# A change to a kernel

A Trainium2 kernel in Tile. Each change is traced through the code before it is run; then its result is given, and at the end why.

## The inputs

From the reference program:

~~~python
kernel_name = 'mk_gnn_resnorm_d4_gnn_r16_0c8bf1'
~~~

The reference program's inputs, by name, type and shape:

~~~text
x: float32 [6250, 256]
src: int32 [106250]
dst: int32 [106250]
edge_weight: float32 [106250]
L0_gnn_weight: float32 [256, 256]
L0_gnn_attn_l: float32 [4, 64]
L0_gnn_attn_r: float32 [4, 64]
L1_gnn_W: float32 [256, 256]
L2_gnn_W1: float32 [256, 256]
L2_gnn_b1: float32 [256]
L2_gnn_W2: float32 [256, 256]
L2_gnn_b2: float32 [256]
L3_gnn_W: float32 [256, 256]
~~~

## The kernel

This version passes the check below. Parts that the changes do not touch are left out, as marked.

~~~python
from contextlib import ExitStack
from itertools import chain
import concourse.bass as bass
import concourse.tile as tile
from concourse import mybir
from concourse.bass import ds
from concourse.masks import make_identity
from concourse._compat import with_exitstack
F32 = mybir.dt.float32
BF = mybir.dt.bfloat16
I32 = mybir.dt.int32
F16 = mybir.dt.float16
U16 = mybir.dt.uint16
AF = mybir.ActivationFunctionType
OP = mybir.AluOpType
# ... lines 16 to 18 left out
PSUM = bass.MemoryType.PSUM
DRAM = bass.MemoryType.DRAM
P = 128
N = 6250
D = 256
E = 106250
NB = 49
NP = NB * P
NE = 831
ETAIL = E - (NE - 1) * P
NG = 7
TR = 119
NS = 880
H, DH = 4, 64
GB = 7
EPS = 1e-5
PAD_NODE = 7680
RC = 4
CW = 416
SC = 8
W = 32
# ... lines 40 to 42 left out
GR = 16
NGR = 392
CAP = 3
TS = CAP + 1
NGP = 416
NGT = NGP * TS // P
LX = 4
KW = NB * GR
ST = 42
KC = 5
PC = 4
BC = 5
PARTS = ((0, 10), (10, 20), (20, NB))
MAXC = 255
RING = 12
# ... lines 58 to 63 stand in the diff
ER = 125
EC = 850
class Graph:
    def __init__(self, ctx, tc):
        self.tc, self.nc = tc, tc.nc
        nc = tc.nc
        self.keep = ctx.enter_context(tc.tile_pool(name="base", bufs=1))
        self.dram = ctx.enter_context(tc.tile_pool(name="bram", bufs=1, space=DRAM))
        self.ident = self.keep.tile([P, P], F32, name="ident")
        make_identity(nc, self.ident)
# ... lines 74 to 86 left out
    def load(self, pool, x, src, dst, edge_weight, w0, attn_l, attn_r):
        nc, V, S, SY = self.nc, self.nc.vector, self.nc.scalar, self.nc.sync
        self.big = big = self.keep.tile([P, NB * P // 2], F32, name="big")
# ... lines 90 to 104 left out
        def copy(to, a):
            S.dma_start(to.rearrange("(p e) -> p e", p=ER), a.rearrange("(p e) -> p e", p=ER))
# ... lines 107 to 109 left out
        self.W0 = self.weight(w0, "W0", SY)
        SY.dma_start(X[:, :LX, :], x[:LX * P, :].rearrange("(b p) d -> p b d", p=P))
        self.AL, self.AR = self.bcast(attn_l, "AL", SY), self.bcast(attn_r, "AR", SY)
# ... lines 113 to 121 left out
    def load_late(self, w1, w2a, b2a, w2b, b2b):
        SY = self.nc.sync
        self.W1, self.W2A, self.W2B = (self.weight(w, n, SY) for w, n in
                                       ((w1, "W1"), (w2a, "W2A"), (w2b, "W2B")))
        self.B2A, self.B2B = self.bcast(b2a, "B2A", SY), self.bcast(b2b, "B2B", SY)
def unfit_edges(g, dst, load):
    tc, nc = g.tc, g.nc
    V, S, T, SY, G = nc.vector, nc.scalar, nc.tensor, nc.sync, nc.gpsimd
    bad_i = g.keep.tile([1, 1], I32, name="bad_i")
    with tc.tile_pool(name="chk", bufs=1) as ck, \
            tc.tile_pool(name="psC", bufs=1, space=PSUM) as ps, tc.manual_schedule():
# ... lines 133 to 141 left out
        ends = ck.tile([TR, 2 * NG + 1], F32, name="ends")
# ... lines 143 to 151 left out
        V.tensor_single_scalar(grp, seq, 4, op=OP.arith_shift_right)
# ... lines 153 to 156 left out
        for i, to in enumerate((fi, la)):
# ... lines 158 to 187 left out
        V.reduce_max(most, over, axis=AX.X)
# ... lines 189 to 207 left out
def sorted_edges(ctx, gr, x, src, dst, edge_weight, w0, attn_l, attn_r, w1, w2a, b2a, w2b, b2b, w3,
                 out):
    tc, nc = gr.tc, gr.nc
    V, S, G, T, SY = nc.vector, nc.scalar, nc.gpsimd, nc.tensor, nc.sync
    ident, cols, ones = gr.ident, gr.cols, gr.ones
    gr.load_late(w1, w2a, b2a, w2b, b2b)
    X, W1, W2A, W2B, B2A, B2B = gr.X, gr.W1, gr.W2A, gr.W2B, gr.B2A, gr.B2B
    HP = gr.XP.bitcast(BF).rearrange("p (b j d) -> p b j d", j=3, d=D)
    epad, wpad = gr.epad, gr.wpad
    keep = ctx.enter_context(tc.tile_pool(name="keep", bufs=1))
    dram = ctx.enter_context(tc.tile_pool(name="dram", bufs=1, space=DRAM))
    rows = ctx.enter_context(tc.tile_pool(name="rows", bufs=2))
# ... lines 220 to 228 left out
    cnt_s = keep.tile([P, NB], F32, name="cnt_s")
    dis1 = keep.tile([P, NB], F32, name="dis1")
    dis2 = keep.tile([P, NB], F32, name="dis2")
    dis3 = keep.tile([P, NB], F32, name="dis3")
    ext = dram.tile([LX * P, D + H], F32, name="ext")
    alt = dram.tile([P * NB, H], F32, name="alt")
    tables = [dram.tile([NP, D], F32, name=f"h{i}") for i in range(3)]
    xs = [dram.tile([NP, D], F32, name=f"x{i}") for i in range(3)]
    adj = dram.tile([NB, P, NP], BF, name="adj")
# ... lines 238 to 240 left out
    def turned(psum, xin, tag="tr", bufs=1):
        pt = psum.tile([P, 2, P], F32, name="tr", tag=tag, bufs=bufs)
        for k in range(2):
            T.transpose(pt[:, k, :], xin[:, k * P:(k + 1) * P], ident)
        xT = rows.tile([P, 2, P], F32, name="xT", bufs=3)
        S.copy(xT, pt)
        return xT
    def times(psum, xT, W, tag="mm", bufs=1):
        ph = psum.tile([P, D], F32, name="mm", tag=tag, bufs=bufs)
        for k in range(2):
            T.matmul(ph, xT[:, k, :], W[:, k, :], start=k == 0, stop=k == 1)
        return ph
    def rsqrt_begin(d, shape):
        s = rows.tile(shape, F32, name="rs", bufs=3)
        S.activation(s, d, AF.Sqrt)
        return s
    def rsqrt_end(y, d, s):
# ... lines 258 to 260 left out
        V.tensor_scalar(s, s, -0.5, 1.5, op0=OP.mult, op1=OP.add)
        V.tensor_mul(y, y, s)
    def rsqrt(y, d, shape):
        rsqrt_end(y, d, rsqrt_begin(d, shape))
    def norm_begin(y, n):
        mv = rows.tile([P, n, 2], F32, name="mv", bufs=3)
        for j in range(n):
            st = rows.tile([P, 6], F32, name="st")
            V.bn_stats(st, y[:, j, :])
# ... lines 270 to 276 stand in the diff
        for j in range(n):
            V.tensor_scalar(to[:, j, :], y[:, j, :], mv[:, j, 0:1], rs[:, j:j + 1],
                            op0=OP.subtract, op1=OP.mult)
    def inverse_root(pool, y, d, least):
        mk = pool.tile([P, NB], F32, name="mk")
        dd = pool.tile([P, NB], F32, name="dd")
        V.tensor_single_scalar(mk, d, 0.0, op=OP.is_gt)
# ... lines 284 to 286 left out
    R = GR + 1
    relT = gr.big[:, :NGT * P // 2].bitcast(BF)
    wT = gr.big[:, NGT * P // 2:NGT * P // 2 + NGT * P]
    sel_b = keep.tile([P, 2 * R - 1], BF, name="sel_b")
# ... lines 291 to 294 left out
    def node_sums(pool, ps, tag, pbufs, htag, bufs, weighted, sums):
        half = NGR * TS // 2
        quar = half // 2
        for c in range(2):
            sl = slice(c * half, (c + 1) * half)
            pc = [ps.tile([R, 512], F32, name="pc", tag=tag, bufs=pbufs) for _ in range(2)]
            for r in range(R):
                oh = pool.tile([P, half], F32 if weighted else BF, name="oh", tag=htag, bufs=bufs)
# ... lines 303 to 305 left out
                else:
                    V.tensor_single_scalar(oh, relT[:, sl], float(r - 1), op=OP.is_equal)
                sel = (sel_f if weighted else sel_b)[:, R - 1 - r:2 * R - 1 - r]
                for h in range(2):
                    T.matmul(pc[h][:, :quar], sel, oh[:, h * quar:(h + 1) * quar], start=r == 0,
                             stop=r == R - 1)
                yield
            for h in range(2):
                V.reduce_sum(sums[:, (2 * c + h) * NGR // 4:(2 * c + h + 1) * NGR // 4],
                             pc[h][:, :quar].rearrange("r (g s) -> r g s", s=TS), axis=AX.X)
            yield
    def by_nodes(ps, tag, bufs, sums, cb, cnt):
        pn = ps.tile([NB, P // GR, R], F32, name="pn", tag=tag, bufs=bufs)
        for j in range(P // GR):
            T.transpose(pn[:, j, :], sums[:, j::P // GR], ident[:R, :R])
        V.tensor_copy(cb, pn[:, :, 1:])
        pb = ps.tile([P, NB], F32, name="pb", tag=tag, bufs=bufs)
        T.transpose(pb, cb.rearrange("b j r -> b (j r)"), ident[:NB, :NB])
        V.tensor_copy(cnt, pb)
    def weigh(bg, ps):
        sums = gr.W0.rearrange("p k d -> p (k d)")[:R, :NGR]
        yield from node_sums(bg, ps, "w", 3, "ok", 2, True, sums)
        by_nodes(ps, "w", 3, sums, gr.AL[:NB, :P].rearrange("b (j r) -> b j r", r=GR), cnt_w)
        yield
        V.tensor_scalar_add(cnt_w, cnt_w, 1.0)
        inverse_root(rows, dis2, cnt_w, 1e-34)
        weighed.append(True)
# ... lines 333 to 349 stand in the diff
            for j0 in range(0, n, 6):
                c = min(6, n - j0)
                _, at = nc.values_load_multi_w_load_instructions(
                    starts[0:1, q0 + j0:q0 + j0 + c], engines=[SPE], min_val=0, max_val=E,
                    skip_runtime_bounds_check_because="a count of edges")
# ... lines 355 to 360 stand in the diff
                            op1=OP.add)
            far = bg.tile([ST * CAP, P], F32, name="far", bufs=1)
            V.tensor_scalar(far[:m], rel[:m], float(GR), 1600.0, op0=OP.is_ge, op1=OP.mult)
            si = bg.tile([ST * CAP, 2, P], I32, name="si", bufs=1)
            V.tensor_single_scalar(si[:m, 0, :], st[:m, 1, :], 7, op=OP.arith_shift_right)
            V.tensor_single_scalar(si[:m, 1, :], st[:m, 1, :], P - 1, op=OP.bitwise_and)
            k3 = bg.tile([ST * CAP, 3, P], F32, name="k3", bufs=1)
            V.tensor_add(k3[:m, 2, :], si[:m, 0, :], far[:m])
            V.tensor_scalar(rel[:m], rel[:m], float(GR), None, op0=OP.min)
            V.scalar_tensor_tensor(k3[:m, 0, :], si[:m, 0, :], float(GR), rel[:m], op0=OP.mult,
                                   op1=OP.add)
# ... lines 372 to 436 stand in the diff
                acc = ps.tile([P, D], F32, name="da", bufs=1)
                for k in range(NB):
                    for j in range(3):
                        T.matmul(acc, AT[:, k, :], HP[:, k, j, :], start=k == 0 and j == 0,
                                 stop=k == NB - 1 and j == 2)
                    if k % SB == SB - 1:
# ... lines 443 to 457 stand in the diff
    built = []
    ident_b = keep.tile([P, P], BF, name="ident_b")
    V.tensor_copy(ident_b, ident)
    one_order = tc.manual_schedule()
    with one_order:
        with tc.tile_pool(name="first", bufs=1) as ft, \
                tc.tile_pool(name="work", bufs=2) as wk, \
                tc.tile_pool(name="psA", bufs=1, space=PSUM) as ps:
            used = [NB * D]
            def room(n):
                used[0] += n
                return gr.XP[:, used[0] - n:used[0]]
            g16 = ft.tile([P, NGP], F32, name="g16")
            G.iota(g16, pattern=[[GR, NGP]], base=0, channel_multiplier=0, allow_small_or_imprecise_dtypes=True)
# ... lines 472 to 474 left out
            G.iota(gi, pattern=[[P // TS * GR, NGT]], base=0, channel_multiplier=GR // TS)
# ... lines 476 to 479 left out
            ones_b = ft.tile([P, 1], BF, name="ones_b")
            V.memset(ones_b, 1.0)
            d0c = ft.tile([P, NG], F32, name="d0c")
            V.tensor_copy(d0c, gr.d_t[:, :, 0])
            lt = room(NG * NGP // 2).bitcast(BF).rearrange("p (k g) -> p k g", k=NG)
# ... lines 485 to 518 left out
            def turned_edges(t, f):
# ... lines 520 to 523 left out
                for k0 in range(0, NG, 4):
                    n = min(4, NG - k0)
                    pt = ps.tile([P, 4, P], F32, name="te", tag="et", bufs=2)
# ... lines 527 to 533 left out
            ahead = {}
            def turn(b):
                if b < NB:
                    ahead[b] = turned(ps, X[:, b, :], tag="tr", bufs=2)
            def attend(b):
                turn(b + 1)
                xT = ahead.pop(b)
                pa = pax[:, b, :] if b < LX else pal[:, b - LX, :]
# ... lines 542 to 571 left out
            def turned_slots(t, to):
                for k0 in range(0, NGT, 4):
                    n = min(4, NGT - k0)
                    pt = ps.tile([P, 4, P], F32, name="ts", tag="et", bufs=2)
# ... lines 576 to 618 left out
            row = ft.tile([1, P], F32, name="row")
# ... lines 620 to 638 left out
            def begin(i):
                z = wk.tile([P, GB, H], F32, name="z")
                V.tensor_add(z, lg.pop(i), xg[i][:, :, D:])
                V.scalar_tensor_tensor(z, z, 0.01, z, op0=OP.mult, op1=OP.max)
                m = wk.tile([P, GB], F32, name="m")
                V.reduce_max(m, z, axis=AX.X)
                V.tensor_sub(z, z, m[:, :, None].to_broadcast([P, GB, H]))
                S.activation(z, z, AF.Exp)
                return z, m
            def middle(i, z, m):
                V.reduce_sum(m, z, axis=AX.X)
                V.reciprocal(m, m)
                V.tensor_mul(z, z, m[:, :, None].to_broadcast([P, GB, H]))
                g = xg.pop(i)[:, :, :D].rearrange("p j (h d) -> p j h d", h=H)
                V.tensor_mul(g, g, z[:, :, :, None].to_broadcast([P, GB, H, DH]))
                tm = wk.tile([P, GB, DH], F32, name="tm")
                V.tensor_add(tm, g[:, :, 0, :], g[:, :, 1, :])
                for h in range(2, H):
                    V.tensor_add(tm, tm, g[:, :, h, :])
# ... lines 658 to 664 stand in the diff
                rsqrt_end(rs[:, :, 0], va, s)
                V.scalar_tensor_tensor(sh[:, :, 0], mv[:, :, 0], -1.0, rs[:, :, 0], op0=OP.mult, op1=OP.mult)
                d = dis1[:, i * GB:(i + 1) * GB]
                V.tensor_mul(rs[:, :, 1], rs[:, :, 0], d)
                V.tensor_mul(sh[:, :, 1], sh[:, :, 0], d)
                for j in range(GB):
                    b = i * GB + j
                    h = wk.tile([P, D], F32, name="h0", bufs=4)
                    S.activation(h, X[:, b, :], AF.Identity, bias=sh[:, j, 1:2], scale=rs[:, j, 1:2])
                    SY.dma_start(tables[0][b * P:(b + 1) * P, :], h)
                for j in range(GB):
                    b = i * GB + j
                    S.activation(X[:, b, :], X[:, b, :], AF.Identity, bias=sh[:, j, 0:1],
                                 scale=rs[:, j, 0:1])
                SY.dma_start(xs[0][i * GB * P:(i + 1) * GB * P, :].rearrange("(b p) d -> p b d", p=P),
# ... lines 680 to 684 left out
            last = None
            for i in range(ng):
                if i + 3 < ng:
                    gather_ext(i + 3)
                if i + 2 < ng:
                    gather_alt(i + 2)
                zm = begin(i)
                if last:
# ... lines 693 to 712 stand in the diff
                oh = hot.tile([P, 2 * Q4, W], F32, name="oh", bufs=3)
                V.tensor_tensor(oh[:, :n, :], cols[:, None, :W].to_broadcast([P, n, W]),
                                e_rel[:, t0:t0 + n, None].to_broadcast([P, n, W]), op=OP.is_equal)
                if weighted:
                    V.tensor_mul(oh[:, :n, :], oh[:, :n, :],
                                 e_w[:, t0:t0 + n, None].to_broadcast([P, n, W]))
                oq = hot.tile([P, 2, WQ], F32, name="oq", bufs=3)
                V.tensor_tensor(oq[:, :nq, :], cols[:, None, :WQ].to_broadcast([P, nq, WQ]),
                                q_rel[:, q0:q0 + nq, None].to_broadcast([P, nq, WQ]), op=OP.is_equal)
                return oh, oq
            def aggregate(layer, table, weighted, sides, finish, nb=NB, first=0):
                hots, at, busy, ready = {0: heads(0, weighted)}, None, [], []
# ... lines 725 to 730 stand in the diff
                    for h in range(2):
                        T.matmul(p2[:, h, :], part[:m, h * P:(h + 1) * P], oq[:m, q % 2, :],
                                 start=True, stop=True)
                    reach = min(NB - 1, REACH + min(b for b in range(NB) if q < DONE[b]))
                    assert FIRST[layer] + reach < begun[0], (layer, q)
                    c = at[q % 8]
                    V.tensor_add(ACT_[:, :, ds(c, WQ)], ACT_[:, :, ds(c, WQ)], p2)
                    ready.extend(b for b in range(nb) if DONE[b] == q + 1)
                for q in range(last):
                    if q % 2 == 0 and q + 2 < last:
                        hots[q // 2 + 1] = heads(q + 2, weighted)
                    for s in sides:
                        s[2] += s[1]
# ... lines 744 to 760 stand in the diff
                        g = gat.tile([P, D], F32, name="g")
                        t = q * Q4 + j
                        G.indirect_dma_start(
                            out=g, out_offset=None, in_=table,
                            in_offset=bass.IndirectOffsetOnAxis(ap=e_srci[:, t:t + 1], axis=0))
                        gs.append(g)
                    p1 = ps.tile([P, D], F32, name="agg", bufs=2)
                    for j in (n - 1, *range(n - 1)):
                        T.matmul(p1[j * W:(j + 1) * W, :], hots[q // 2][0][:, q % 2 * Q4 + j, :], gs[j],
                                 start=True, stop=True)
                    part = hot.tile([P, D], F32, name="part")
                    S.copy(part[:n * W, :], p1[:n * W, :])
# ... lines 773 to 789 stand in the diff
            def sums(o, Wt):
                if o % RING == 0 and o:
                    V.tensor_add(slot(o)[:, :, :WQ], slot(o)[:, :, :WQ], ACT_[:, :, RING * P:])
# ... lines 793 to 799 stand in the diff
                o += RING
# ... lines 801 to 895 stand in the diff
                loads = [(k0, c0, min(BC, b1 - c0)) for b0, b1 in PARTS for k0 in range(0, NB, PC)
                         for c0 in range(b0, b1, BC)]
                ads = []
                def load():
                    if loads:
                        k0, c0, m = loads.pop(0)
                        n = min(PC, NB - k0)
                        ad = adp.tile([P, BC, PC * P], BF, name="ad", bufs=4)
                        SY.dma_start(ad[:, :m, :n * P],
                                     adj[c0:c0 + m, :, k0 * P:(k0 + n) * P].rearrange("b p c -> p b c"))
                        ads.append(ad)
                for _ in range(3):
                    load()
                for b0, b1 in PARTS:
                    first, final = b0 == 0, b1 == NB
                    for i, k0 in enumerate(range(0, NB, PC)):
                        n = min(PC, NB - k0)
                        if not first:
                            pre = adp.tile([P, PC, D], F32, name="pre")
                            SY.dma_start(pre[:, :n, :], l3[i].rearrange("p (k d) -> p k d", d=D)[:, :n, :])
                        if final:
                            xr = gr.big[:, i % 3 * PC * D:(i % 3 + 1) * PC * D].rearrange("p (k d) -> p k d", d=D)
                            SY.dma_start(xr[:, :n, :], xs[2][k0 * P:(k0 + n) * P, :].rearrange(
                                "(k p) d -> p k d", p=P))
                            for k in range(n):
                                V.scalar_tensor_tensor(xr[:, k, :], pre[:, k, :], dis3[:, k0 + k:k0 + k + 1],
                                                       xr[:, k, :], op0=OP.mult, op1=OP.add)
                        acc = ps.tile([P, PC, D], F32, name="acc", bufs=2)
                        for b in range(b0, b1):
                            if (b - b0) % BC == 0:
                                ad = ads.pop(0)
                                load()
                            while b not in split or final and len(split) < NB:
                                yield
                            for k in range(n):
                                for j in range(3):
                                    T.matmul(acc[:, k, :], ad[:, (b - b0) % BC, k * P:(k + 1) * P],
                                             HP[:, b, j, :], start=b == b0 and k % 2 == 0 and j == 0,
                                             stop=b == b1 - 1 and j == 2, skip_group_check=True)
                            yield
                        if first:
                            pre = adp.tile([P, PC, D], F32, name="pre")
                            S.copy(pre[:, :n, :], acc[:, :n, :])
                        elif not final:
                            V.tensor_add(pre[:, :n, :], pre[:, :n, :], acc[:, :n, :])
                        if not final:
                            SY.dma_start(l3[i].rearrange("p (k d) -> p k d", d=D)[:, :n, :], pre[:, :n, :])
                            continue
# ... lines 944 to 950 stand in the diff
                                         xr[:, :m, :])
                        if m < n:
                            SY.dma_start(out[full:, :], xr[:N - full, m, :])
            with tc.tile_pool(name="bg", bufs=2) as bg, \
                    tc.tile_pool(name="psC2", bufs=1, space=PSUM) as pb:
# ... lines 956 to 961 stand in the diff
            with tc.tile_pool(name="adp", bufs=2) as adp, \
                    tc.tile_pool(name="psD", bufs=1, space=PSUM) as pd:
                side = dense(adp, pd)
                aggregate(2, tables[2], True, [(side, 1.7)], finish3)
                for _ in side:
                    pass
@with_exitstack
def any_edges(ctx, gr, x, src, dst, edge_weight, w0, attn_l, attn_r, w1, w2a, b2a, w2b, b2b, w3, out):
    tc, nc = gr.tc, gr.nc
    V, S, G, T, SY = nc.vector, nc.scalar, nc.gpsimd, nc.tensor, nc.sync
    keep = ctx.enter_context(tc.tile_pool(name="keep", bufs=1))
    dram = ctx.enter_context(tc.tile_pool(name="dram", bufs=1, space=DRAM))
    rows = ctx.enter_context(tc.tile_pool(name="rows", bufs=3))
    ident, cols = gr.ident, gr.cols
    gr.load_late(w1, w2a, b2a, w2b, b2b)
    X, W0, W1, W2A, W2B, B2A, B2B = gr.X, gr.W0, gr.W1, gr.W2A, gr.W2B, gr.B2A, gr.B2B
    AL, AR = gr.AL, gr.AR
    full = (NB - 1) * P
    W3R = keep.tile([P, 2, D], F32, name="W3R")
    SY.dma_start(W3R, w3.rearrange("(k p) d -> p k d", p=P))
    W3 = keep.tile([P, 2, D], F32, name="W3")
# ... lines 983 to 988 left out
    cnt_s = keep.tile([P, NB], F32, name="cnt_s")
    dis1 = keep.tile([P, NB], F32, name="dis1")
    dis2 = keep.tile([P, NB], F32, name="dis2")
    dis3 = keep.tile([P, NB], F32, name="dis3")
    ext = dram.tile([NP, D + 8], F32, name="ext")
    alt = dram.tile([NP, H], F32, name="alt")
    tables = [dram.tile([NP, D], F32, name=f"h{i}") for i in range(4)]
# ... lines 996 to 1005 left out
    def matmul_rows(psum, xin, W):
        pt = psum.tile([P, 2, P], F32, name="tr")
        for k in range(2):
            T.transpose(pt[:, k, :], xin[:, k * P:(k + 1) * P], ident)
        xT = rows.tile([P, 2, P], F32, name="xT")
        V.tensor_copy(xT, pt)
        ph = psum.tile([P, D], F32, name="mm")
# ... lines 1013 to 1015 left out
    def layernorm(y, b0, n):
        mv = rows.tile([P, n, 2], F32, name="mv", bufs=2)
# ... lines 1018 to 1021 left out
        va = rows.tile([P, n], F32, name="va", bufs=2)
# ... lines 1023 to 1032 left out
    with tc.tile_pool(name="edges", bufs=1) as ed, \
            tc.tile_pool(name="work", bufs=2) as wk, \
            tc.tile_pool(name="psA", bufs=1, space=PSUM) as ps:
        def turned_edges(t, name):
# ... lines 1037 to 1041 left out
            for g in range(NG):
                pt = ps.tile([P, P], F32, name="tr")
# ... lines 1044 to 1053 left out
        for b in range(NB):
            ph = matmul_rows(ps, X[:, b, :], W0)
# ... lines 1056 to 1103 left out
        def split(f, name):
# ... lines 1105 to 1108 left out
            blk = room(NE)
            V.tensor_copy(blk, k2)
            V.tensor_single_scalar(k2, k, P - 1, op=OP.bitwise_and)
            loc = room(NE)
            V.tensor_copy(loc, k2)
            return blk, loc
        def degrees(blk, loc, weight, cnt, cntw):
            q = 1 if weight is None else 2
            pd = ps.tile([P, q, NB], F32, name="deg")
            for t0 in range(0, NE, RC):
                n = min(RC, NE - t0)
                ol = wk.tile([P, RC, P], F32, name="ol")
                V.tensor_tensor(ol[:, :n, :], cols[:, None, :].to_broadcast([P, n, P]),
                                loc[:, t0:t0 + n, None].to_broadcast([P, n, P]), op=OP.is_equal)
                ob = wk.tile([P, RC, q, NB], F32, name="ob")
# ... lines 1124 to 1134 left out
        def sort(name, blk, cnt, rec, meta, srt, off):
# ... lines 1136 to 1173 left out
            ph = wk.tile([P, NE], I32, name="ki2", bufs=1)
# ... lines 1175 to 1216 left out
    gat = ctx.enter_context(tc.tile_pool(name="gat", bufs=12))
    hot = ctx.enter_context(tc.tile_pool(name="hot", bufs=4))
    ps = ctx.enter_context(tc.tile_pool(name="psB", bufs=2, space=PSUM))
# ... lines 1220 to 1222 left out
        pt = ps.tile([P, 2, P], F32, name="tr")
# ... lines 1224 to 1228 left out
        for s0 in range(0, NS, SC):
# ... lines 1230 to 1250 left out
        ph = matmul_rows(ps, X[:, b, :], W1)
        h = rows.tile([P, D], F32, name="h")
        S.activation(h, ph, AF.Copy, scale=dis1[:, b:b + 1])
# ... lines 1254 to 1262 left out
        ph = matmul_rows(ps, X[:, b, :], W2A)
# ... lines 1264 to 1270 left out
        ph = matmul_rows(ps, h, W2B)
# ... lines 1272 to 1282 left out
        ph = matmul_rows(ps, X[:, b, :], W3)
# ... lines 1284 to 1296 left out
def kernel(**inputs):
# ... lines 1298 to 1302 left out
    for name in _INS:
        a = _np.ascontiguousarray(inputs[name])
        arrays[f"in_{name}_dram"] = a
        args.append(nc.dram_tensor(f"in_{name}_dram", a.shape, mybir.dt.from_np(a.dtype),
                                   kind="ExternalInput").ap())
    args.append(nc.dram_tensor("out_0_dram", (N, D), F32, kind="ExternalOutput").ap())
# ... lines 1309 to 1312 left out
~~~

## The check

Each version is built for the chip and then run in the instruction-level simulator with its race detector on. The run must end, and the outputs must be finite and agree with the reference within bounds. A version can fail by a data race, a semaphore race, a deadlock, NaN or inf, wrong values, a read of memory that it has not written, or a refusal by the build. The simulator fills memory that was never written with NaN and refuses most reads of bytes that still belong to an earlier tile. Tile gives a tile its slot at its first write; tiles of one tag take their slots in the order in which the code first writes them, while other ready work may be reordered; a deadlock over slots is found when the kernel is built. The race detector takes semaphore waits and drains, with what follows from them, as order. Queue order serves between TensorE's matmuls and transposes, except in the row-tile case below; on another engine it does not order a compute instruction's write after an earlier compute instruction's read, whatever the distance. It also counts as data races, when nothing orders them, two engines on one PSUM bank and 32-partition quadrant, reads included; two matmuls from different row tiles of one tiling mode into one bank and quadrant; and two Pool instructions in which different Q7 cores both read or both write the same 16 partitions, the cores being counted from each operand's start partition. A wait on an engine's compute instruction covers its earlier compute instructions. Most reads of SBUF or PSUM bytes last written under another tensor's name are refused, padding included.

## Change 1, to the kernel above

~~~diff
--- before.py
+++ after.py
@@ -58,6 +58,7 @@
 ND = 13
 NS1 = NB - ND
 SB = 7
+LATE = 7
 DONE = [min(NQ, -(-(17 * (b + 1) + 6) // 4)) for b in range(NB)]
 REACH = 2
 FIRST = (0, NS1 + REACH, NS1 + REACH + NB, NS1 + REACH + 2 * NB)
@@ -270,7 +271,7 @@
             V.bn_aggr(mv[:, j, :], st)
         va = rows.tile([P, n], F32, name="va", bufs=3)
         V.tensor_scalar_add(va, mv[:, :, 1], EPS)
-        return mv, va, rsqrt_begin(va, [P, n])
+        return mv, va
     def norm_end(to, y, n, mv, va, s):
         rs = rows.tile([P, n], F32, name="rstd", bufs=2)
         rsqrt_end(rs, va, s)
@@ -333,17 +334,13 @@
         yield
     weighed, parted = [], []
     def build(bg, ps, more, finish_dense):
-        while not weighed:
-            yield
         it = bg.tile([P, KW], F16, name="it", bufs=1)
         G.iota(it, pattern=[[1, KW]], base=0, channel_multiplier=0,
                allow_small_or_imprecise_dtypes=True)
         sg = bg.tile([ST * CAP, 1], F32, name="sg", bufs=1)
         G.iota(sg, pattern=[[0, 1]], base=0, channel_multiplier=1, allow_small_or_imprecise_dtypes=True)
-        key = bg.tile([P, NGR * CAP], F16, name="key", bufs=1)
-        loc = bg.tile([P, NGR * CAP], F16, name="loc", bufs=1)
-        blk = bg.tile([P, NGR * CAP], F16, name="blk", bufs=1)
-        AT = gr.big.bitcast(BF).rearrange("p (k q) -> p k q", q=P)
+        ATs = [bg.tile([P, NB, P], BF, name="AT", bufs=1), gr.big.bitcast(BF).rearrange("p (k q) -> p k q", q=P)]
+        keys = {}
         def stage(q0, n):
             m = n * CAP
             st = bg.tile([ST * CAP, 2, P], I32, name="st", bufs=1)
@@ -355,6 +352,8 @@
                 for j in range(c):
                     SY.dma_start(st[(j0 + j) * CAP:(j0 + j + 1) * CAP, :, :],
                                  epad[:, ds(at[j], CAP * P)].rearrange("a (i p) -> i a p", p=P))
+                yield
+            for _ in range(LATE):
                 yield
             rel = bg.tile([ST * CAP, P], F32, name="rel", bufs=1)
             V.tensor_scalar(rel[:m], st[:m, 0, :], grp[:m, 0:1], float(-GR * q0), op0=OP.subtract,
@@ -372,65 +371,76 @@
             V.tensor_add(k3[:m, 0, :], k3[:m, 0, :], far[:m])
             V.tensor_copy(k3[:m, 1, :], si[:m, 1, :])
             yield
-            for i, t in enumerate((key, loc, blk)):
-                pt = ps.tile([P, P], F32, name="stt", tag="w", bufs=3)
-                T.transpose(pt[:, :m], k3[:m, i, :], ident[:m, :m])
-                V.tensor_copy(t[:, q0 * CAP:q0 * CAP + m], pt[:, :m])
+            kt = bg.tile([P, 3, ST * CAP], F16, name="key")
+            pt = ps.tile([P, 3, ST * CAP], F32, name="stt", tag="w", bufs=3)
+            for i in range(3):
+                T.transpose(pt[:, i, :m], k3[:m, i, :], ident[:m, :m])
+            def keep_keys():
+                V.tensor_copy(kt[:, :, :m], pt[:, :, :m])
+                for j in range(n):
+                    keys[q0 + j] = kt[:, :, j * CAP:(j + 1) * CAP]
+            behind(keep_keys)
             yield
         grp = bg.tile([ST * CAP, 1], F32, name="grp", bufs=1)
         V.memset(grp, 0.0)
-        one = bg.tile([ST * CAP, ST], F32, name="one", bufs=1)
-        edge = bg.tile([ST * CAP, ST], F32, name="edge", bufs=1)
+        k3 = bg.tile([ST * CAP, 3, P], F32, name="k3", bufs=1)
+        one, edge = k3[:, 0, :ST], k3[:, 1, :ST]
         G.iota(edge, pattern=[[CAP, ST]], base=0, channel_multiplier=0,
                allow_small_or_imprecise_dtypes=True)
         V.tensor_scalar(one, edge, sg, None, op0=OP.is_le)
         V.reduce_sum(grp, one, axis=AX.X)
         V.tensor_scalar(grp, grp, -1.0, float(GR), op0=OP.add, op1=OP.mult)
+        V.memset(cnt_s, 1.0)
+        pending = []
+        def behind(empty=None):
+            while pending:
+                pending.pop(0)()
+            if empty:
+                pending.append(empty)
+        order = [*range(NS1 - 2, NB), *range(NS1 - 2)]
         q1 = (NS1 - 2) * P // GR
         stages = [(q, min(ST, q2 - q)) for q0, q2 in ((q1, NGR), (0, q1))
                   for q in range(q0, q2, ST)]
         groups = [q for q0, n in stages for q in range(q0, q0 + n)]
         halves = {q0 + n // 2: k for k, (q0, n) in enumerate(stages)}
         ends = {q0 + n - 1 for q0, n in stages}
-        yield from stage(*stages[0])
-        ahead = iter(())
-        V.memset(cnt_s, 1.0)
         def hots(q):
-            s0 = q * CAP
-            ok = bg.tile([P, CAP, KW], BF, name="ok")
+            key = keys.pop(q)
+            ok = bg.tile([P, CAP, KW + NB], BF, name="ok")
             ol = bg.tile([P, CAP, P], BF, name="olb")
-            ob = bg.tile([P, CAP, NB], BF, name="obb")
-            for t, n, f in ((ol, P, loc), (ob, NB, blk)):
+            for t, n, k in ((ol, P, 1), (ok[:, :, KW:], NB, 2)):
                 V.tensor_tensor(t, it[:, None, :n].to_broadcast([P, CAP, n]),
-                                f[:, s0:s0 + CAP, None].to_broadcast([P, CAP, n]), op=OP.is_equal)
+                                key[:, k, :, None].to_broadcast([P, CAP, n]), op=OP.is_equal)
             for i in range(CAP):
-                V.tensor_scalar(ok[:, i, :], it, key[:, s0 + i:s0 + i + 1], None, op0=OP.is_equal)
-            return ok, ol, ob
-        after = hots(groups[0])
-        for i, q in enumerate(groups):
-            if q in halves and halves[q] + 1 < len(stages):
-                ahead = stage(*stages[halves[q] + 1])
-            next(ahead, None)
-            if q in ends:
-                yield from ahead
-            b, r = divmod(q, P // GR)
-            ok, ol, ob = after
-            after = hots(groups[i + 1]) if i + 1 < NGR else None
-            for h, (c0, c1) in enumerate(((0, 25), (25, NB))):
-                pa = ps.tile([P, 512], F32, name="pa", tag="w", bufs=3)
-                m = (c1 - c0) * GR
-                for j in range(CAP):
-                    T.matmul(pa[:, :m], ol[:, j, :], ok[:, j, c0 * GR:c1 * GR], start=j == 0,
-                             stop=j == CAP - 1, skip_group_check=True)
-                    if h:
-                        T.matmul(pa[:, m:m + NB], ol[:, j, :], ob[:, j, :], start=False,
-                                 stop=j == CAP - 1, skip_group_check=True)
-                S.copy(AT[:, c0:c1, r * GR:(r + 1) * GR], pa[:, :m].rearrange("p (k g) -> p k g", g=GR))
-                if h:
-                    V.tensor_add(cnt_s, cnt_s, pa[:, m:m + NB])
-            yield
-            if r < P // GR - 1:
-                continue
+                V.tensor_scalar(ok[:, i, :KW], it, key[:, 0, i:i + 1], None, op0=OP.is_equal)
+            return ok, ol
+        def count(b, AT):
+            for r in range(P // GR):
+                q = b * P // GR + r
+                if q in halves and halves[q] + 1 < len(stages):
+                    ahead[0] = stage(*stages[halves[q] + 1])
+                next(ahead[0], None)
+                if q in ends:
+                    yield from ahead[0]
+                    behind()
+                ok, ol = after.pop()
+                i = groups.index(q)
+                if i + 1 < NGR:
+                    after.append(hots(groups[i + 1]))
+                for h, (c0, c1) in enumerate(((0, 25), (25, NB))):
+                    pa = ps.tile([P, 512], F32, name="pa", tag="w", bufs=3)
+                    m, c = (c1 - c0) * GR, (KW + NB if h else c1 * GR)
+                    for j in range(CAP):
+                        T.matmul(pa[:, :c - c0 * GR], ol[:, j, :], ok[:, j, c0 * GR:c], start=j == 0,
+                                 stop=j == CAP - 1)
+                    def empty(pa=pa, c0=c0, c1=c1, m=m, h=h, r=r):
+                        S.copy(AT[:, c0:c1, r * GR:(r + 1) * GR], pa[:, :m].rearrange("p (k g) -> p k g", g=GR))
+                        if h:
+                            V.tensor_add(cnt_s, cnt_s, pa[:, m:m + NB])
+                    behind(empty)
+                yield
+        def use(b, AT):
+            behind()
             if b >= NS1:
                 while not parted:
                     yield
@@ -443,15 +453,43 @@
                         yield
                 more.append(finish_dense(b, acc))
             V.tensor_add(AT[:, b, :], AT[:, b, :], ident_b)
-            for k0 in range(0, NB, KC):
+            for k0 in sorted(range(0, NB, KC), key=lambda k: k <= b < k + KC):
                 n = min(KC, NB - k0)
                 tp = ps.tile([P, KC, P], BF, name="tp", tag="w", bufs=3)
                 for k in range(n):
                     T.transpose(tp[:, k, :], AT[:, k0 + k, :], ident_b)
-                ac = bg.tile([P, KC, P], BF, name="ac", bufs=3)
-                S.copy(ac[:, :n, :], tp[:, :n, :])
-                SY.dma_start(adj[b, :, k0 * P:(k0 + n) * P], ac[:, :n, :].rearrange("p k q -> p (k q)"))
-                yield
+                def empty(tp=tp, k0=k0, n=n):
+                    ac = bg.tile([P, KC, P], BF, name="ac", bufs=3)
+                    S.copy(ac[:, :n, :], tp[:, :n, :])
+                    SY.dma_start(adj[b, :, k0 * P:(k0 + n) * P], ac[:, :n, :].rearrange("p k q -> p (k q)"))
+                behind(empty)
+                yield
+        first = stage(*stages[0])
+        for _ in range(-(-stages[0][1] // 6)):
+            next(first)
+            yield
+        while not weighed:
+            yield
+        yield from first
+        behind()
+        ahead, after = [iter(())], [hots(groups[0])]
+        last = None
+        for i, b in enumerate(order):
+            AT = ATs[i % 2]
+            steps = use(*last) if last else iter(())
+            share = (17 if last and last[0] >= NS1 else 10) / (P // GR)
+            due = 0.0
+            for _ in count(b, AT):
+                yield
+                due += share
+                while due >= 1:
+                    due -= 1
+                    if next(steps, steps) is None:
+                        yield
+            yield from steps
+            last = b, AT
+        yield from use(*last)
+        behind()
         inverse_root(rows, dis3, cnt_s, 1.0)
         built.append(True)
         yield
@@ -658,7 +696,8 @@
                 Xi = X[:, i * GB:(i + 1) * GB, :]
                 xh = Xi.rearrange("p j (h d) -> p j h d", h=H)
                 V.tensor_add(xh, xh, tm[:, :, None, :].to_broadcast([P, GB, H, DH]))
-                return norm_begin(Xi, GB)
+                mv, va = norm_begin(Xi, GB)
+                return mv, va, rsqrt_begin(va, [P, GB])
             def end(i, mv, va, s):
                 rs = wk.tile([P, GB, 2], F32, name="rstd")
                 sh = wk.tile([P, GB, 2], F32, name="sh")
@@ -693,20 +732,12 @@
                     end(*last)
                 last = i, *middle(i, *zm)
             end(*last)
-        with tc.tile_pool(name="acct", bufs=1) as ap, tc.tile_pool(name="gat", bufs=20) as gat, \
-                tc.tile_pool(name="hot", bufs=2) as hot, \
+        with tc.tile_pool(name="acct", bufs=1) as ap, tc.tile_pool(name="gat", bufs=16) as gat, \
+                tc.tile_pool(name="hot", bufs=2) as hot, tc.tile_pool(name="fin", bufs=2) as fin, \
                 tc.tile_pool(name="psB", bufs=1, space=PSUM) as ps:
             ACT_ = ap.tile([P, 2, RING * P + WQ], F32, name="ACCT")
             V.memset(ACT_, 0.0)
             begun = [RING]
-            W3R = hot.tile([P, 2, D], F32, name="W3R", bufs=1)
-            SY.dma_start(W3R, w3.rearrange("(k p) d -> p k d", p=P))
-            W3 = ap.tile([P, 2, D], F32, name="W3")
-            for k in range(2):
-                pt = ps.tile([P, 2, P], F32, name="w3", tag="ep")
-                for o in range(2):
-                    T.transpose(pt[:, o, :], W3R[:, o, k * P:(k + 1) * P], ident)
-                V.tensor_copy(W3[:, k, :], pt.rearrange("p o q -> p (o q)"))
             def heads(q0, weighted):
                 t0 = q0 * Q4
                 n, nq = min(2 * Q4, NE - t0), min(2, NQ - q0)
@@ -725,6 +756,12 @@
                 late = None
                 last = DONE[nb - 1]
                 sides = [[*s, 0.0] for s in sides]
+                def step(begin):
+                    if more:
+                        busy.append(more.pop(0))
+                    if ready and len(busy) < 2 and begin:
+                        busy.append(finish(ready.pop(0)))
+                    busy[:] = [f for f in busy if next(f, True) is None]
                 def second(q, part, m):
                     p2 = ps.tile([P, 2, WQ], F32, name="agq")
                     oq = hots[q // 2][1]
@@ -744,17 +781,14 @@
                         while s[2] >= 1:
                             next(s[0], None)
                             s[2] -= 1
+                    step(q >= first)
                     if late:
                         second(*late)
                     if q % 8 == 0:
                         _, at = nc.values_load_multi_w_load_instructions(
                             d0[0:1, layer, q:q + 8], engines=[DVE], min_val=0, max_val=RING * P - 1,
                             skip_runtime_bounds_check_because="a node in the ring")
-                    if more:
-                        busy.append(more.pop(0))
-                    if ready and len(busy) < 2 and q >= first:
-                        busy.append(finish(ready.pop(0)))
-                    busy = [f for f in busy if next(f, True) is None]
+                    step(q >= first)
                     n = min(Q4, NE - q * Q4)
                     gs = []
                     for j in range(n):
@@ -773,17 +807,14 @@
                     late = q, part, n * W
                 second(*late)
                 while busy or ready or nb < NB and len(joined) < NB - nb:
-                    if more:
-                        busy.append(more.pop(0))
-                    if ready and len(busy) < 2:
-                        busy.append(finish(ready.pop(0)))
-                    busy = [f for f in busy if next(f, True) is None]
+                    step(True)
                     for s in sides:
                         next(s[0], None)
                 for o in range(FIRST[layer] + nb, FIRST[layer + 1]):
                     if o % RING == 0:
                         V.memset(ACT_[:, :, RING * P:], 0.0)
-                    follow(o, own(o))
+                    for _ in follow(o, own(o)):
+                        pass
             more, joined = [], []
             def slot(o):
                 return ACT_[:, :, o % RING * P:(o % RING + 1) * P]
@@ -793,7 +824,7 @@
                     V.memset(ACT_[:, :, RING * P:], 0.0)
                 return times(ps, slot(o), Wt, tag="ep")
             def fetch(table, b, name):
-                row = rows.tile([P, D], F32, name=name, bufs=3)
+                row = fin.tile([P, D], F32, name=name, bufs=4 if name == "own" else 3)
                 SY.dma_start(row, table[b * P:(b + 1) * P, :])
                 return row
             def own(o):
@@ -801,95 +832,132 @@
                 for l in (1, 2):
                     if FIRST[l] <= o < FIRST[l + 1]:
                         return fetch(tables[l], o - FIRST[l], "own")
-            def follow(o, row):
-                if row is not None:
-                    pt = ps.tile([P, 2, P], F32, name="own", tag="ep")
-                    for k in range(2):
-                        T.transpose(pt[:, k, :], row[:, k * P:(k + 1) * P], ident)
+            def begin(o, pt):
+                if pt is not None:
                     V.tensor_copy(slot(o), pt)
                 elif o + RING < FIRST[1]:
                     V.memset(slot(o), 0.0)
                 assert begun[0] == o + RING
                 begun[0] += 1
-            def leave1(b, y, nb):
-                norm_end(y, y, 1, *nb)
-                SY.dma_start(xs[1][b * P:(b + 1) * P, :], y[:, 0, :])
-                row = rows.tile([P, D], F32, name="row")
-                S.activation(row, y[:, 0, :], AF.Copy, scale=dis2[:, b:b + 1])
-                SY.dma_start(tables[1][b * P:(b + 1) * P, :], row)
+            def turn(row):
+                pt = ps.tile([P, 2, P], F32, name="own", tag="ep")
+                for k in range(2):
+                    T.transpose(pt[:, k, :], row[:, k * P:(k + 1) * P], ident)
+                return pt
+            taken = []
+            def bank():
+                while taken:
+                    yield
+                taken.append(True)
+            def follow(o, row):
+                pt = None
+                if row is not None:
+                    yield from bank()
+                    pt = turn(row)
+                    yield
+                    taken.pop()
+                begin(o, pt)
+            def transposed(y):
+                yield from bank()
+                pt = turn(y)
+                yield
+                xT = rows.tile([P, 2, P], F32, name="xT", bufs=3)
+                S.copy(xT, pt)
+                taken.pop()
+                yield
+                return xT
+            def normalized(y):
+                mv, va = norm_begin(y, 1)
+                yield
+                s = rsqrt_begin(va, [P, 1])
+                yield
+                norm_end(y, y, 1, mv, va, s)
             def in_parts():
                 ahead = [fetch(tables[0], b, "own") for b in range(2)]
-                for b in range(NB):
+                h = None
+                for b in range(NB + 1):
                     if b + 2 < NB:
                         ahead.append(fetch(tables[0], b + 2, "own"))
-                    parts(ahead.pop(0), b)
+                    if b:
+                        parts(h, b - 1)
+                    if b < NB:
+                        h = ahead.pop(0)
+                        S.copy(HP[:, b, 0, :], h)
                     yield
                 parted.append(True)
             def parts(h, b):
-                S.copy(HP[:, b, 0, :], h)
                 V.tensor_sub(h, h, HP[:, b, 0, :])
                 V.tensor_copy(HP[:, b, 1, :], h)
                 V.tensor_sub(HP[:, b, 2, :], h, HP[:, b, 1, :])
+            def rest1(b, ph, xr):
+                y = fin.tile([P, 1, D], F32, name="y", bufs=3)
+                V.scalar_tensor_tensor(y[:, 0, :], ph, dis1[:, b:b + 1], xr, op0=OP.mult, op1=OP.add)
+                taken.pop()
+                yield from normalized(y)
+                SY.dma_start(xs[1][b * P:(b + 1) * P, :], y[:, 0, :])
+                yield
+                row = fin.tile([P, D], F32, name="row")
+                S.activation(row, y[:, 0, :], AF.Copy, scale=dis2[:, b:b + 1])
+                SY.dma_start(tables[1][b * P:(b + 1) * P, :], row)
             def finish1(b):
                 assert weighed
                 xr, o = fetch(xs[0], b, "xr"), own(b)
                 yield
-                y = rows.tile([P, 1, D], F32, name="y")
-                V.scalar_tensor_tensor(y[:, 0, :], sums(b, W1), dis1[:, b:b + 1], xr, op0=OP.mult,
-                                       op1=OP.add)
-                nb = norm_begin(y, 1)
-                yield
-                leave1(b, y, nb)
-                yield
-                follow(b, o)
+                yield from bank()
+                ph = sums(b, W1)
+                yield
+                yield from rest1(b, ph, xr)
+                yield from follow(b, o)
             def finish_dense(b, acc):
                 xr = fetch(xs[0], b, "xr")
-                a = rows.tile([P, D], F32, name="h")
+                a = fin.tile([P, D], F32, name="h")
                 S.copy(a, acc)
                 yield
-                xT = turned(ps, a, tag="ep")
-                yield
-                y = rows.tile([P, 1, D], F32, name="y")
-                V.scalar_tensor_tensor(y[:, 0, :], times(ps, xT, W1, tag="ep"), dis1[:, b:b + 1], xr, op0=OP.mult,
-                                       op1=OP.add)
-                nb = norm_begin(y, 1)
-                yield
-                leave1(b, y, nb)
+                xT = yield from transposed(a)
+                yield from bank()
+                ph = times(ps, xT, W1, tag="ep")
+                yield
+                yield from rest1(b, ph, xr)
                 joined.append(b)
             def finish2(b):
                 o = own(FIRST[1] + b)
                 yield
-                h = rows.tile([P, D], F32, name="h")
-                V.scalar_tensor_tensor(h, sums(FIRST[1] + b, W2A), dis2[:, b:b + 1], B2A, op0=OP.mult, op1=OP.add)
-                row = rows.tile([P, D], F32, name="row")
+                yield from bank()
+                ph = sums(FIRST[1] + b, W2A)
+                yield
+                h = fin.tile([P, D], F32, name="h")
+                V.scalar_tensor_tensor(h, ph, dis2[:, b:b + 1], B2A, op0=OP.mult, op1=OP.add)
+                taken.pop()
+                row = fin.tile([P, D], F32, name="row")
                 V.tensor_scalar(row, h, 0.0, dis2[:, b:b + 1], op0=OP.max, op1=OP.mult)
                 SY.dma_start(tables[2][b * P:(b + 1) * P, :], row)
                 yield
-                follow(FIRST[1] + b, o)
+                yield from follow(FIRST[1] + b, o)
             def finish3(b):
                 assert built
                 xr, o = fetch(xs[1], b, "xr"), own(FIRST[2] + b)
                 yield
-                h = rows.tile([P, D], F32, name="h")
-                V.scalar_tensor_tensor(h, sums(FIRST[2] + b, W2B), dis2[:, b:b + 1], B2B, op0=OP.mult,
-                                       op1=OP.add)
-                y = rows.tile([P, 1, D], F32, name="y")
+                yield from bank()
+                ph = sums(FIRST[2] + b, W2B)
+                yield
+                h = fin.tile([P, D], F32, name="h")
+                V.scalar_tensor_tensor(h, ph, dis2[:, b:b + 1], B2B, op0=OP.mult, op1=OP.add)
+                taken.pop()
+                y = fin.tile([P, 1, D], F32, name="y", bufs=3)
                 V.scalar_tensor_tensor(y[:, 0, :], h, 0.0, xr, op0=OP.max, op1=OP.add)
-                nb = norm_begin(y, 1)
-                yield
-                norm_end(y, y, 1, *nb)
+                yield from normalized(y)
                 SY.dma_start(xs[2][b * P:(b + 1) * P, :], y[:, 0, :])
-                follow(FIRST[2] + b, o)
-                yield
-                xT = turned(ps, y[:, 0, :], tag="ep")
-                yield
-                h = rows.tile([P, D], F32, name="h")
-                S.activation(h, times(ps, xT, W3, tag="ep"), AF.Copy, scale=dis3[:, b:b + 1])
+                yield from follow(FIRST[2] + b, o)
+                xT = yield from transposed(y[:, 0, :])
+                yield from bank()
+                ph = times(ps, xT, W3, tag="ep")
+                yield
+                h = fin.tile([P, D], F32, name="h")
+                S.activation(h, ph, AF.Copy, scale=dis3[:, b:b + 1])
+                taken.pop()
                 S.copy(HP[:, b, 0, :], h)
                 yield
-                V.tensor_sub(h, h, HP[:, b, 0, :])
-                V.tensor_copy(HP[:, b, 1, :], h)
-                V.tensor_sub(HP[:, b, 2, :], h, HP[:, b, 1, :])
+                parts(h, b)
                 split.append(b)
             split = []
             def dense(adp, ps):
@@ -944,7 +1012,8 @@
                         for k in range(n):
                             V.scalar_tensor_tensor(xr[:, k, :], acc[:, k, :], dis3[:, k0 + k:k0 + k + 1],
                                                    xr[:, k, :], op0=OP.mult, op1=OP.add)
-                        norm_end(xr, xr, n, *norm_begin(xr[:, :n, :], n))
+                        mv, va = norm_begin(xr[:, :n, :], n)
+                        norm_end(xr, xr, n, mv, va, rsqrt_begin(va, [P, n]))
                         m = min(n, NB - 1 - k0)
                         if m:
                             SY.dma_start(out[k0 * P:(k0 + m) * P, :].rearrange("(b p) d -> p b d", p=P),
@@ -956,6 +1025,14 @@
                 side = build(bg, pb, more, finish_dense)
                 aggregate(0, tables[0], False, [(chain(weigh(bg, pb), in_parts()), 3.0), (side, 2.75)], finish1,
                           NS1, 14)
+                for o, a in enumerate((gr.AL, gr.AR)):
+                    SY.dma_start(a, w3[o * P:(o + 1) * P, :])
+                W3 = gr.W0
+                for k in range(2):
+                    pt = ps.tile([P, 2, P], F32, name="own", tag="ep")
+                    for o, a in enumerate((gr.AL, gr.AR)):
+                        T.transpose(pt[:, o, :], a[:, k * P:(k + 1) * P], ident)
+                    V.tensor_copy(W3[:, k, :], pt.rearrange("p o q -> p (o q)"))
                 aggregate(1, tables[1], True, [(side, 2.95)], finish2)
                 for _ in side:
                     pass
~~~

### Trace

**Step 1. The hunks.**
- `LATE = 7`: idle yields in `stage`.
- `norm_begin` returns `(mv, va)`; the Sqrt moves to its callers.
- `build`: `key`/`loc`/`blk` become `kt` (tag `key`, 2 slots). `AT` becomes two buffers, a bg tile and `gr.big`. `one`/`edge` live in a `k3` tile. One `stt` bank holds three transposes. `obb` moves into `ok` columns 784..832. PSUM drains are deferred by `behind`. `count` and `use` interleave.
- `middle` and `dense`: new norm calls.
- Pools: `gat` 20 to 16, new `fin`, early W3 removed.
- `aggregate`: `step`, called twice per q.
- `begin`, `turn`, `bank`, `follow`, `transposed`, `normalized`, rewritten finishers: PSUM tag `ep` (1 slot) guarded by `taken`.
- W3 rebuilt in `gr.W0` through `gr.AL`/`gr.AR`.

**Step 2. The first stage before `weighed`.** Does the prefix stop short of compute? n=42 gives seven chunks, each ending in a yield, and `-(-42 // 6)` is 7 calls, so only DMAs into `st` are issued. `weigh` holds `pc` pairs in tag `w` over yields, and build takes no `w` tile until `while not weighed` ends. The two do not interleave on that tag. `gr.big` still carries relT/wT then; only `ATs[1]` aliases it, and its first write comes in count #2, after `weighed`.

**Step 3. `k3` shared.** The outer `k3` [126,3,128] has slot 0 of tag `k3`. `one` and `edge` are fully written, then read into `grp`. The stage's own `k3` first writes only after `yield from first`. All readers are traced before it.

**Step 4. Keys.** Stages are q1=272: (272,42), (314,42), (356,36), then (0,42)...(210,42), (252,20). Halfway through stage 0 (q=293) stage 1 starts. It needs 7+7+1+1 = 16 yields, and 20 groups remain. At an end, `yield from ahead[0]; behind()` forces `keep_keys` before `hots(groups[i+1])` pops the next key. Is a `kt` slot reused while live? Stage 2's `kt` is written after q=335, and stage 0's keys were all popped by q=313. `order` runs 34..48, 0..33, so q follows `groups` exactly. After the last q, `i + 1 < NGR` is false and `after` stays empty.

**Step 5. Shapes of the counting matmuls.** For h=0, `ok` 0:400 goes into `pa[:, :400]`. For h=1, 400:833 goes into 433 columns with m=384, and counts land at 384:433. That is below 512 f32, one bank. `start=j == 0` clears the bank once, and j=1,2 add over the same columns, now as one group rather than two. `ok` is wholly written: KW by the three `tensor_scalar`, 49 by `tensor_tensor`. `stt` is 3*126*4 = 1512 B, one bank; only `:m` is written and only `:m` is read. Its three transposes never accumulate, so clearing bits does no harm.

**Step 6. Slots of `w` with deferred drains.** `behind` holds at most one pending tile. A new `pa`, `tp` or `stt` is written, then the previous one's drain is traced. The third tile back is always drained earlier in the trace; three slots suffice. `ok`/`olb` have 2 slots: hots(i+1) needs the slot of i-1, whose matmuls are already traced.

**Step 7. AT aliasing.** Count i writes `ATs[i%2]` while `use(*last)` reads the other. Could the final `empty` of a block come after `use` starts? `use` begins with `behind()`. `yield from steps` finishes every reader before that buffer is filled again. A leftover pending drain then reads `tp`, not AT. Diagonal: `V.tensor_add(AT[:, b, :] ...)` precedes all transposes. The last `behind()` precedes `inverse_root(... cnt_s ...)`.

**Step 8. `ep` and the lock.** With one slot, a second `ep` tile between a write and its read could cycle. Uses: `sums` and both `times` calls follow `yield from bank()`; `turn` is called in `follow` and `transposed` after it; every `taken.pop()` follows the traced read. In the layer tail and at the W3 block, `busy` is empty, so `taken` is empty and `for _ in follow(...)` cannot spin.

**Step 9. Does `assert begun[0] == o + RING` hold?** That needs finishers b and b+1 to follow in order. b acquires `sums` at least one step before b+1 and both take the same steps up to `follow`; there a finisher with an `own` row takes at least one yield more, and b, a step ahead and visited first, still reaches `begin` first. D never releases and reacquires within one turn, so b waits at most one turn for it and is visited before b+1. Order holds. The ring assert needs fewer than 10 blocks of backlog: a block arrives every 4.25 q = 8.5 steps, and two finishers of 5 to 10 steps (waits for the bank apart) run together. Layer 0 starts at q=14 with DONE = 6, 10 passed: backlog 2. `assert weighed`: weigh needs 38 nexts, and q=14 has had about 45.

**Step 10. `fin` and `rows` slots.** `own` has 4. in_parts at trip b holds b-1, b, b+1, b+2, exactly four; tile b-2 was released by `parts` at trip b-1. Finishers fetch `own` in layer 0 only late (tables[1] begins at o+12 = 38, b=26, q near 115), while in_parts ends near q=30. `xr`, `y`, `mv`, `va`, `rs` have 3: two finishers plus one dense. Dense blocks arrive 25 build yields apart, about 18 steps, longer than one's life. `da` has one slot: its `S.copy` is traced at the next `step`, far before the next acc. In finish3, `h` (2 slots) lives over one yield, with at most one short `h` between. In layer 2 the side's immediate norm comes only in the final part, once all blocks are in `split`, so no finisher holds an `mv` beside it.

**Step 11. `in_parts` tail.** At b=49 nothing is fetched, `parts(h, 48)` runs, then `parted`. HP is complete before `acc` matmuls.

**Step 12. W3.** After aggregate 0 all readers of AL and W0 in `weigh` are traced. The DMAs fill AL and AR, the transposes read them, and `W3[:, k, :]` is written before finish3. The layout equals the old one. AR's declared width is in a left-out line.

**Step 13. `at` and rows.** `second(*late)` still precedes the reload at q%8==0. Table rows read by `own` are written many blocks earlier, or all joined before the tail. The names `turn` and `begin` are rebound after their earlier users finish.

**Step 14. Space.** bg grows 12544+1512-7056-336 = 6664 B, plus zero for ok/obb. gat gives 4096, W3R and W3 give 4096. `fin` takes 14 KiB, against 12 KiB for the same names in `rows`, if left-out lines do not use them. Net is about +0.5 KiB in the first two layers. The full total cannot be formed.

**Step 15. Weighing.** No certain fault appears. The residual risks are space and a slot cycle. The riskiest new access is the one-slot `ep` bank held over yields, closed by `while taken: yield`. The version is expected to pass.

Verdict before the run: it passes the check (chance of passing: 80 in 100).

### Result

The version passed the check. It also gave the right result on a Trainium2 chip.

## Why change 1 passed

A near version read memory that it had not written, or went out of bounds:

~~~text
RuntimeError: Attempt to read data for sbuf tensor AT_2113 (id: 353) accessed memory that's potentially conflicting with
  - h0_2047 (line 711, id: 341)
~~~

From that version to this one:

~~~diff
--- before.py
+++ after.py
@@ -434,5 +434,5 @@
                         T.matmul(pa[:, :c - c0 * GR], ol[:, j, :], ok[:, j, c0 * GR:c], start=j == 0,
                                  stop=j == CAP - 1)
-                    def empty(pa=pa, c0=c0, c1=c1, m=m, h=h):
+                    def empty(pa=pa, c0=c0, c1=c1, m=m, h=h, r=r):
                         S.copy(AT[:, c0:c1, r * GR:(r + 1) * GR], pa[:, :m].rearrange("p (k g) -> p k g", g=GR))
                         if h:
~~~

The easiest place to break is the deferred PSUM drain in `count`. `behind(empty)` runs the previous closure, not the new one. The h=0 drain of a group runs inside the h=1 call of the same group, but in the first block, where no `use` steps run in between, the h=1 drain runs only in the next trip of `for r in range(P // GR)`, when the loop variable has moved on. Python looks up a free name when the closure is called, so `r` must be fixed when the closure is made. `def empty(pa=pa, c0=c0, c1=c1, m=m, h=h, r=r)` does that.

In the near version, without `r=r`, each h=1 drain of the first block but the last wrote the following group's columns. `AT[:, 25:49, 0:16]` was then never written in the fresh bg tile. The first `use` has b=34, below `NS1` = 36, so it runs no dense matmuls; it reads those bytes first in `V.tensor_add(AT[:, b, :], AT[:, b, :], ident_b)` and then in the transposes. Those bytes still belonged to an `h0` tile of the closed `work` pool, which fits the refusal of a read of `AT` in conflict with `h0`. The r=7 drain of the first block runs in the first trip of the next block's `count`, before the first block's `use` has started; the finished generator's `r` is still 7.

The other late names are safe: `AT` is an argument of each `count` generator, the `b` that the `empty` of `use` reads is an argument of each `use` generator, and `keep_keys` reads locals of a `stage` that rebinds none of them, and `keys`; it and the other names from outside the generators are never rebound. The rule is Python's, from the code; the message shows a read of `AT` over bytes of an `h0` tile.

The trace in hindsight. The forecast was right. One statement is false: step 8 says that every `taken.pop()` follows the traced read, but in `follow` the pop comes before `begin(o, pt)`, which holds the `V.tensor_copy(slot(o), pt)`. It does no harm, since no yield stands between them and no other finisher can take the bank. The counts hold on recount: 16 yields against 20 groups, 433 columns with 49 counts, 1512 B for `stt`, 6664 B of bg growth, 25 build yields per dense block.

Steps 6 and 7 treated the deferred drains as a question of slots and of which buffer is read, and closed that correctly. Neither asked which `r` the drain uses when it finally runs, so the one line the near run shows to be decisive was not tested. Steps 8 and 9 carry the `ep` lock and the follow order. The result settles the doubts about space and a slot cycle. Step 12 left AR's width to an unprinted line, and step 14 could form no full total.

To carry over. When a change defers work into closures that run in a later loop trip, list every free name of each closure and check that its value is bound at definition or cannot change before the call; then check that every slice of the target tile is still written once.
